# A change to a kernel

A Trainium2 kernel in raw Bass. Each change is traced through the code before it is run; then its result is given, and at the end why.

## The inputs

From the reference program:

~~~python
kernel_name = 'mk_xattn_ffn_d1_seqx_r8_073fe8'
~~~

The reference program's inputs, by name, type and shape:

~~~text
x: float32 [8, 128, 256]
ctx_512: float32 [8, 128, 64]
L0_xattn_Wq: float32 [256, 256]
L0_xattn_Wkv_expand: float32 [512, 64]
L0_xattn_Wout: float32 [256, 256]
L0_ffn_gate_weight: float32 [8, 256]
L0_ffn_gate_lora_A: float32 [16, 256]
L0_ffn_gate_lora_B: float32 [8, 16]
L0_ffn_gate_up_proj: float32 [8, 256, 256]
L0_ffn_down_proj: float32 [8, 128, 256]
L0_ffn_gup_lora_A: float32 [8, 16, 256]
L0_ffn_gup_lora_B: float32 [8, 256, 16]
L0_ffn_down_lora_A: float32 [8, 16, 128]
L0_ffn_down_lora_B: float32 [8, 256, 16]
~~~

## The kernel

This version passes the check below. Parts that the changes do not touch are left out, as marked.

~~~python
import concourse.bass as bass
# ... lines 2 to 7 stand in the diff
ALU = mybir.AluOpType
ACT = mybir.ActivationFunctionType
AX = mybir.AxisListType
def cross_attention_moe_kernel(nc, x, ctx_kv, Wq, Wkv, Wout, gate_w, gate_A, gate_B,
                               gate_up, down, gup_A, gup_B, down_A, down_B, out):
    P = 128
    B, S, H = x.shape
    L = ctx_kv.shape[2]
    HD = 16
    NH = H // HD
    E = gate_w.shape[0]
    R = gate_A.shape[0]
    I = down.shape[1]
    HC = H // P
    NT = B
    GT = 4
    NP = NT // 2
    PN = 2 * P
    NC = NH // 4
# ... lines 27 to 30 left out
    MASKED = -2.0 ** 127
# ... lines 32 to 38 stand in the diff
    SPARE = (7, 1)
# ... lines 40 to 45 stand in the diff
            return ctx.enter_context(nc.sbuf_tensor(name, shape, dt))
        def sem(name):
            return ctx.enter_context(nc.semaphore(name))
# ... lines 49 to 57 stand in the diff
        wkv_d = sb("wkv_d", [P, 2 * H])
        woT = sb("woT", [P, HC, H])
# ... lines 60 to 62 left out
        upB = sb("upB", [P, HC, E, 32])
        dnB = sb("dnB", [P, HC, E, 32])
# ... lines 65 to 70 stand in the diff
        ident = sb("ident", [P, P])
# ... lines 72 to 75 left out
        zero_col = sb("zero_col", [P, 1])
# ... lines 77 to 85 left out
        oT_sb = sb("oT_sb", [P, 4, P])
# ... lines 87 to 104 stand in the diff
        chosen = sb("chosen", [P, NT, E], BF16)
        ahead = [sb(f"ahead{g}", [P, len(GROUP[g]) + 1, E], BF16) for g in range(2)]
        tri = sb("tri", [P, P], BF16)
        ones = sb("ones", [P, P], BF16)
        slot = sb("slot", [P, NT, E])
        both = sb("both", [P, 2, NT])
        slot_sum = sb("slot_sum", [P, NT])
        index = sb("index", [P, 2, NT], U32)
        lsub = sb("lsub", [P, NT, E])
        lexp = sb("lexp", [P, NT, E])
        picked = sb("picked", [P, 2, NT, E])
# ... lines 116 to 118 left out
        wts = sb("wts", [P, 2, NT])
# ... lines 120 to 137 left out
        with ExitStack() as early:
            def sbe(name, shape, dt=F32):
                return early.enter_context(nc.sbuf_tensor(name, shape, dt))
            xhat = sbe("xhat", [P, 4, H])
# ... lines 142 to 149 stand in the diff
            q_f = sbe("q_f", [P, NC, NT * P])
# ... lines 151 to 156 stand in the diff
        X_BANK = lambda p: bank[(1, 4, 4, 7)[p]]
# ... lines 158 to 160 left out
        V_BANK = lambda g, k: bank[(4, 6)[k] if g else 6 + k]
# ... lines 162 to 172 stand in the diff
                c, j = divmod(n, 4)
                return w_up[:, c, j:E:4, :]
            return w_dn[:, n % 4:E:4, :]
# ... lines 176 to 182 stand in the diff
            if name not in made:
                made[name] = sem(name)
            return made[name]
# ... lines 186 to 189 left out
        out_v = out.rearrange("b s h -> s b h")
# ... lines 191 to 193 left out
        def _(sp):
# ... lines 195 to 211 left out
            sp.dma_start(gb_raw[:, :], gate_B).then_inc(ld["gate"], 16)
            sp.dma_start(gw_raw[:, :], gate_w).then_inc(ld["gate"], 16)
# ... lines 214 to 250 stand in the diff
            step = [0]
            def link(ins):
                step[0] += 1
                ins.then_inc(S_("pool_chain"), 1)
                pool.wait_ge(S_("pool_chain"), step[0])
# ... lines 256 to 304 left out
            for k in range(2):
                pool.iota(xrow1[:, :, k, H:H + 1].bitcast(I32), pattern=[[P, len(GROUP[1])], [0, 1]], base=TILES[1] * P + k * ROWS[1],
# ... lines 307 to 318 stand in the diff
                                            bounds_check=E * ROWS[g] - 1).then_inc(S_(f"x_scattered{g}"), 16)
            def gather_back(b):
                if b == 0:
                    pool.wait_ge(S_("y_stored"), 16 * TILES[0])
                    pool.wait_ge(S_("pv_done"), NT)
                for k in range(2):
                    pool.indirect_dma_start(yg[:, k, b, :], None, xs[0], bass.IndirectOffsetOnAxis(ap=index[:, k, b:b + 1], axis=0),
                                            bounds_check=E * ROWS[0] - 1).then_inc(y_back[b], 16)
            def scatter_tile(n):
# ... lines 328 to 334 stand in the diff
                j = T_ORDER[c]
# ... lines 336 to 338 left out
            for b in range(NT):
# ... lines 340 to 342 left out
                mask_chunk(b, 1)
# ... lines 344 to 365 stand in the diff
                act.activation(out_, in_, ACT.Copy, scale=scale).then_inc(S_(done), 1)
            act.dma_start(wkv_raw[:, :, :], wkv_v).then_inc(ld["wkv"], 16)
            act.dma_start(ctx_sb[:, 0:GT, :], ctx_v[:, 0:GT, :]).then_inc(ld["ctx0"], 16)
# ... lines 369 to 395 left out
            def values(g):
                act.wait_ge(S_("v_ones"), 1)
                for k in range(2):
# ... lines 399 to 407 stand in the diff
                w = (H, XW)[g]
                act.dma_start(rows, blank[:, None, 0:w].to_broadcast([P, hi - lo, w])).then_inc(S_(f"filled{g}"), 16)
# ... lines 410 to 426 left out
            def o_T_copy(b):
                act.wait_ge(S_("o_T"), b + 1)
                if b:
                    act.wait_ge(S_("o_out"), b)
                copy(o_T[:, :, :].rearrange("p a n -> p (a n)"), OT_BANK(b), "o_T_copied")
            def x2T_copy(t):
                act.wait_ge(S_("x2_T"), t + 1)
                copy(x2T[:, t, :, :], X2_BANK(t), "x2T_copied")
# ... lines 435 to 440 left out
            def x2_again(t):
                normalised(t, xrow1[:, t - GROUP[1][0], 1, 0:H], "x2hat_again")
            def x_copy(n):
# ... lines 444 to 450 stand in the diff
                    act.wait_ge(S_("gated_ready"), n - 1)
# ... lines 452 to 458 stand in the diff
            wq_copy()
# ... lines 460 to 473 left out
            for b in range(NT):
# ... lines 475 to 490 left out
                if b == 2:
                    input_copy(3)
# ... lines 493 to 499 stand in the diff
# ... lines 500 to 503 left out
                if b == GT:
# ... lines 505 to 550 stand in the diff
            def link(ins):
                step[0] += 1
                ins.then_inc(S_("dve_chain"), 1)
                dve.wait_ge(S_("dve_chain"), step[0])
# ... lines 555 to 604 left out
            def softmax_divide(b):
                dve.wait_ge(S_("on_ready"), b + 1)
                if b:
                    dve.wait_ge(S_("o_T"), b)
                dve.reciprocal(r_den[:, :, :], on[:, :, :, HD]).then_inc(S_("r_den_ready"), 1)
                dve.wait_ge(S_("r_den_ready"), b + 1)
                dve.tensor_tensor(o_heads, on[:, :, :, 0:HD], r_den[:, :, :, None].to_broadcast([P, 2, NH // 2, HD]), ALU.mult)\
                    .then_inc(S_("o_nat_ready"), 1)
            def residual(b):
                dve.wait_ge(S_("o_out"), b + 1)
                dve.tensor_tensor(x_sb[:, b, :], bank[7][:, 0:H], x_sb[:, b, :], ALU.add).then_inc(S_("x1_ready"), 1)
            def second_stats(b):
                dve.wait_ge(S_("x1_ready"), b + 1)
                norm_stats(1, b, "mv2_ready")
            def choose(r):
                ts = ROUTED[r]
                lo, hi, n = ts[0], ts[-1] + 1, len(ts)
# ... lines 622 to 624 left out
# ... lines 625 to 636 stand in the diff
                    j = t - GROUP[g][0]
                    ins = dve.tensor_tensor(ahead[g][:, j + 1, :], ahead[g][:, j, :], chosen[:, t, :], ALU.add)
                    if t == ts[-1]:
                        ins.then_inc(S_("chosen_ready"), 1)
                    else:
                        link(ins)
            def slots(r):
                ts = ROUTED[r]
# ... lines 645 to 651 stand in the diff
                dve.wait_ge(S_("slot_max"), r + 1)
                link(dve.tensor_tensor(both[:, 1, lo:hi], slot_sum[:, lo:hi], both[:, 0, lo:hi], ALU.subtract))
# ... lines 654 to 660 stand in the diff
# ... lines 661 to 672 left out
                dve.tensor_scalar(row_x[g][:, :], row_y[g][:, :], float(E * ROWS[g] + (SPARE[g] - 1) * P), None, ALU.min).then_inc(S_("tiles_mapped"), 1)
            def less_max(lo, hi):
# ... lines 675 to 684 stand in the diff
                for k in range(2):
                    link(dve.tensor_tensor(picked[:, k, lo:hi, :], picked[:, k, lo:hi, :], lexp[:, lo:hi, :], ALU.mult))
                link(dve.reduce_sum(e_two[:, :, lo:hi], picked[:, :, lo:hi, :], AX.X))
                link(dve.tensor_tensor(e_sum[:, lo:hi], e_two[:, 0, lo:hi], e_two[:, 1, lo:hi], ALU.add))
                link(dve.reciprocal(e_inv[:, lo:hi], e_sum[:, lo:hi]))
# ... lines 690 to 697 stand in the diff
                                         op0=ALU.mult, op1=ALU.add).then_inc(S_("out_ready"), 1)
            def gate(n):
                dve.wait_ge(S_("silu_ready"), n + 1)
                if n >= 2:
                    dve.wait_ge(S_("hT_ready"), n - 1)
                dve.tensor_tensor(h_f[:, n % 2, :], bank[2 + n % 2][:, I:2 * I], silu[:, n % 2, :], ALU.mult)\
# ... lines 704 to 712 stand in the diff
                    dve.wait_ge(S_("down_ready"), n - 1)
                dve.tensor_copy(hT[:, n % 2, :], bank[4][:, 0:P]).then_inc(S_("hT_copied"), 1)
            dve.memset(zero_col[:, :], 0.0).then_inc(S_("masks_made"), 1)
# ... lines 716 to 742 left out
            for b in range(NT):
# ... lines 744 to 751 left out
# ... lines 752 to 763 stand in the diff
# ... lines 764 to 774 left out
# ... lines 775 to 815 stand in the diff
        def _(pe):
            def products(out_, pairs, done=None, start=True, stop=True, **kw):
                for i, (a, m) in enumerate(pairs):
                    last = pe.matmul(out_, a, m, start=start and i == 0, stop=stop and i == len(pairs) - 1, **kw)
                if done:
                    last.then_inc(S_(done), 1)
# ... lines 822 to 969 left out
            def on_T(b):
# ... lines 971 to 973 left out
                else:
                    pe.wait_ge(S_("o_nat_ready"), b)
# ... lines 976 to 982 stand in the diff
            def o_T_(b):
                pe.wait_ge(S_("o_nat_ready"), b + 1)
# ... lines 985 to 992 stand in the diff
                    last = pe.transpose(OT_BANK(b)[:, ic * P:(ic + 1) * P],
                                        o_nat[:, :, :].rearrange("p h d -> p (h d)")[:, ic * P:(ic + 1) * P], ident[:, :])
                last.then_inc(S_("o_T"), 1)
            def out_proj(b):
                pe.wait_ge(S_("o_T_copied"), b + 1)
                if b:
                    pe.wait_ge(S_("x1_ready"), b)
                else:
                    pe.wait_ge(S_("xT_ready"), NP)
                products(bank[7][:, 0:H], [(o_T[:, ic, :], woT[:, ic, :]) for ic in range(HC)], "o_out")
            def x2_T(t):
                pe.wait_ge(S_("x2hat_ready"), t + 1)
                if t:
                    pe.wait_ge(S_("x2T_copied"), t)
                if t == GT - 1:
# ... lines 1008 to 1017 stand in the diff
                last.then_inc(S_("x2_T"), 1)
            def values(b):
                pe.wait_ge(S_("probs_ready"), NC * (b + 1))
                pe.wait_ge(S_("v_ready"), 2 * (b // GT + 1))
# ... lines 1022 to 1035 left out
                                         probsT[:, b % 2, 4 * j + c, :], start=True, stop=True)
# ... lines 1037 to 1044 stand in the diff
                    pe.wait_ge(S_("wr_ready"), 1)
                pe.wait_ge(S_("x2T_copied"), ROUTED[r][-1] + 1)
                for t in ROUTED[r]:
                    products(lg_at(t), [(x2T[:, t, ic, :], wr[:, ic, :]) for ic in range(HC)],
                             "lg_ready" if t == ROUTED[r][-1] else None)
            def positions(r):
# ... lines 1051 to 1074 stand in the diff
            columns = {}
            def gate_up(n):
                g = 0 if n < TILE0[1] else 1
                if n == TILE0[g]:
                    pe.wait_ge(S_("tiles_mapped"), g + 1)
                if n == 0:
# ... lines 1081 to 1092 stand in the diff
                    pe.wait_ge(S_("oT_copied"), NT)
                else:
                    pe.wait_ge(S_("hT_copied"), n)
                pe.transpose(bank[4][:, 0:P], h_f[:, n % 2, :], ident[:, :]).then_inc(S_("hT_ready"), 1)
            def down_step(n):
                pe.wait_ge(S_("hT_copied"), n + 1)
                if n == 0:
                    pe.wait_ge(S_("o_T_copied"), NT)
# ... lines 1101 to 1108 stand in the diff
            context_T(0)
# ... lines 1110 to 1133 left out
            for b in range(NT):
# ... lines 1135 to 1158 left out
                if b == 2:
                    x_T(3)
# ... lines 1161 to 1170 stand in the diff
# ... lines 1171 to 1182 left out
                if b == 3:
# ... lines 1184 to 1240 stand in the diff
        "L0_ffn_gup_lora_A", "L0_ffn_gup_lora_B", "L0_ffn_down_lora_A", "L0_ffn_down_lora_B"]
# ... lines 1242 to 1257 left out
~~~

## The check

Each version is built for the chip and then run in the instruction-level simulator with its race detector on. The run must end, and the outputs must be finite and agree with the reference within bounds. A version can fail by a data race, a semaphore race, a deadlock, NaN or inf, wrong values, a read of memory that it has not written, or a refusal by the build. The simulator fills memory that was never written with NaN and refuses most reads of bytes that still belong to an earlier tile. The race detector takes semaphore waits and drains, with what follows from them, as order. Queue order serves between TensorE's matmuls and transposes, except in the row-tile case below; on another engine it does not order a compute instruction's write after an earlier compute instruction's read, whatever the distance. It also counts as data races, when nothing orders them, two engines on one PSUM bank and 32-partition quadrant, reads included; two matmuls from different row tiles of one tiling mode into one bank and quadrant; and two Pool instructions in which different Q7 cores both read or both write the same 16 partitions, the cores being counted from each operand's start partition. A wait on an engine's compute instruction covers its earlier compute instructions. Most reads of SBUF or PSUM bytes last written under another tensor's name are refused, padding included.

## Change 1, to the kernel above

~~~diff
--- before.py
+++ after.py
@@ -2,6 +2,7 @@
 from concourse import mybir
 from contextlib import ExitStack
 F32 = mybir.dt.float32
+F32R = mybir.dt.float32r
 BF16 = mybir.dt.bfloat16
 I32 = mybir.dt.int32
 U32 = mybir.dt.uint32
@@ -32,7 +33,7 @@
     NM = (HC + 1) * E // 2
     T_ORDER = (2, 3, 0, 1)
     MERGE_BANK = lambda n: (4, 6, 7)[n % 3] if n < 6 else (4, 6)[n % 2]
-    ROUTED = ((0, 1, 2), (3, 4), (5, 6), (7,))
+    ROUTED = ((0, 1), (2, 3), (4, 5), (6,), (7,))
     GROUP = (range(0, 3), range(3, NT))
     ROWS = [len(g) * P for g in GROUP]
     TILES = [(2 * n + E * (P - 1)) // P for n in ROWS]
@@ -40,6 +41,9 @@
     TILE0 = (0, TILES[0])
     NTILE = sum(TILES)
     XW = 272
+    HIGHS = (0, 4, 1, 5, 2, 3, 6, 8, 9, 7, 10, 11)
+    HIGHS_AT = ((), (0,), (4, 1), (5,), (2,), (3,), (6,), (8,))
+    LOWS_AT = (0, 1, 2, 1, 1, 1, 1, 0)
     ctx = ExitStack()
     with ctx:
         def sb(name, shape, dt=F32):
@@ -49,9 +53,6 @@
         x_sb = sb("x_sb", [P, NT, H])
         ctx_sb = sb("ctx_sb", [P, NT, L])
         cT = sb("cT", [P, NT * P])
-        wo_raw = sb("wo_raw", [P, HC, H])
-        gw_raw = sb("gw_raw", [E, H])
-        ga_raw = sb("ga_raw", [R, H])
         gb_raw = sb("gb_raw", [E, R])
         gbT = sb("gbT", [R, E])
         wq_d = sb("wq_d", [P, HC, H])
@@ -65,6 +66,10 @@
         loraBT = sb("loraBT", [P, 2, 2, H])
         up_w = sb("up_w", [P, HC, E, 2 * I])
         dn_w = sb("dn_w", [P, E, H])
+        up_hi = sb("up_hi", [P, HC, E, 2 * I], F32R)
+        dn_hi = sb("dn_hi", [P, E, H], F32R)
+        up_lo = sb("up_lo", [P, HC, E, 2 * I], F32R)
+        dn_lo = sb("dn_lo", [P, E, H], F32R)
         probsT = sb("probsT", [P, 2, NH, P])
         yg = probsT[:, :, :, :].rearrange("p k h n -> p (k h n)").rearrange("p (k t c) -> p k t c", k=2, c=H)
         v_sb = sb("v_sb", [P, NT, NH, VW])
@@ -87,18 +92,14 @@
         r_den = sb("r_den", [P, 2, NH // 2])
         o_nat = sb("o_nat", [P, NH, HD])
         o_T = sb("o_T", [P, HC, P])
-        xrow0 = sb("xrow0", [P, len(GROUP[0]), H])
         xrow1 = sb("xrow1", [P, len(GROUP[1]), 2, XW])
         blank = sb("blank", [P, XW])
         dump = sb("dump", [P, TILES[1]], I32)
         y_row = sb("y_row", [P, TILES[1]], U32)
-        y_sb = sb("y_sb", [P, NTILE, H])
-        silu = sb("silu", [P, 2, P])
-        h_f = sb("h_f", [P, 2, P])
-        hT = sb("hT", [P, 2, P])
+        warm = sb("warm", [P, 1])
         lg = sb("lg", [P, NT, E])
         lmax = sb("lmax", [P, NT])
-        outranks = sb("outranks", [P, NT, E, 2 * E])
+        outranks = sb("outranks", [P, 2, E, 2 * E])
         earlier = sb("earlier", [P, E, E])
         upto = sb("upto", [1, E, E])
         rank = sb("rank", [P, NT, E])
@@ -142,8 +143,20 @@
             xT = sbe("xT", [P, 2, HC, PN])
             wq_raw = sbe("wq_raw", [P, HC, H])
             wkv_raw = sbe("wkv_raw", [P, 2 * HC, L])
-        x2T = sb("x2T", [P, NT, HC, P])
+            wo_raw = sbe("wo_raw", [P, HC, H])
+            gw_raw = sbe("gw_raw", [E, H])
+            ga_raw = sbe("ga_raw", [R, H])
+        with ExitStack() as early:
+            x2T = early.enter_context(nc.sbuf_tensor("x2T", [P, NT, HC, P], F32))
+        xh_hi = sb("xh_hi", [P, 3, HC, P], F32R)
+        xh_lo = sb("xh_lo", [P, 3, HC, P], F32R)
+        hT_hi = sb("hT_hi", [P, 2, P], F32R)
+        hT_lo = sb("hT_lo", [P, 2, P], F32R)
         xh = sb("xh", [P, 3, HC, P])
+        h_f = sb("h_f", [P, 2, P])
+        hT = sb("hT", [P, 2, P])
+        silu = sb("silu", [P, 2, P])
+        xrow0 = sb("xrow0", [P, len(GROUP[0]), H])
         with ExitStack() as early:
             def sbe(name, shape, dt=F32):
                 return early.enter_context(nc.sbuf_tensor(name, shape, dt))
@@ -151,6 +164,7 @@
             k_f = sbe("k_f", [P, NC, NT * P])
         xt = sb("xt", [P, NTILE, XW])
         rest_of_qk = sb("rest_of_qk", [P, 8 * P * 8 - NTILE * XW])
+        y_at = lambda n: xt[:, n, 0:H]
         xs = [nc.dram_tensor(f"xs{g}", (E * ROWS[g] + SPARE[g] * P, (H, XW)[g]), F32, kind="Internal").ap() for g in range(2)]
         ys1 = nc.dram_tensor("ys1", (TILES[1] * P + 2 * ROWS[1], H), F32, kind="Internal").ap()
         bank = [ctx.enter_context(nc.psum_tensor(f"bank{i}", [P, 512], F32)) for i in range(8)]
@@ -162,11 +176,12 @@
         S_BANK = lambda b, j: bank[j if b < 2 else j % 2]
         M_BANK = lambda b: bank[6][0:NH, PN:PN + P]
         OT_BANK = lambda b: bank[6 if b < NT - 2 else 5][:, 0:HC * P]
-        X2_BANK = lambda t: bank[0 if t == GT - 1 else 5][:, 0:HC * P].rearrange("p (a n) -> p a n", a=HC)
+        X2_BANK = lambda t: bank[0 if t in (3, 4, 5) else 5][:, 0:HC * P].rearrange("p (a n) -> p a n", a=HC)
         XT_BANK = lambda n: bank[7 if n >= TILE0[1] and n % 2 else 0][:, 0:HC * P].rearrange("p (a n) -> p a n", a=HC)
         lg_at = lambda t: bank[1][:, t * E:(t + 1) * E]
-        slot_at = lambda t: bank[1][:, (NT + t) * E:(NT + t + 1) * E]
-        count_at = lambda g: bank[1][0:1, (2 * NT + g) * E:(2 * NT + g + 1) * E]
+        call_of = lambda t: [t in r for r in ROUTED].index(True)
+        slot_at = lambda lo, hi: bank[1 if call_of(lo) < 2 else 7][:, (NT + lo) * E:(NT + hi) * E]
+        count_at = lambda g: bank[7 if g else 1][0:1, 2 * NT * E:(2 * NT + 1) * E]
         group_of = lambda t: 0 if t in GROUP[0] else 1
         def merge_slice(w_up, w_dn, n):
             if n < HC * E // 2:
@@ -176,7 +191,9 @@
         ld = {n: sem("ld_" + n) for n in ("x0", "x1", "x2", "x3", "ctx0", "ctx1", "wq", "wkv", "wo", "gate", "upA", "upB",
                                           "dnA", "dnB", "up0", "up1", "dn")}
         m_loaded = [sem(f"m_loaded{i}") for i in range(2)]
-        tile_loaded = [sem(f"tile_loaded{n}") for n in range(NTILE)]
+        load_of = lambda n: (n + 1) // 2 if n < TILES[0] else (TILES[0] + 1) // 2 + (n - TILES[0] + 1) // 2
+        loaded_with = [sum(load_of(m) == load_of(n) for m in range(NTILE)) for n in range(NTILE)]
+        tile_loaded = [sem(f"tile_loaded{k}") for k in range(load_of(NTILE - 1) + 1)]
         y_back = [sem(f"y_back{b}") for b in range(NT)]
         made = {}
         def S_(name):
@@ -214,37 +231,37 @@
             sp.dma_start(ga_raw[:, :], gate_A).then_inc(ld["gate"], 16)
             for b in range(1, NT):
                 load_max(b)
-            def load_tiles(g):
-                sp.wait_ge(S_("tiles_mapped"), g + 1)
-                sp.wait_ge(S_(f"x_scattered{g}"), 16 * 2 * len(GROUP[g]))
-                if g == 0:
-                    sp.wait_ge(S_("sT_ready"), NC * NT)
-                for i in range(TILES[g]):
+            def load_tiles(g, lo, hi):
+                if lo == 0:
+                    sp.wait_ge(S_("tiles_mapped"), g + 1)
+                    sp.wait_ge(S_(f"x_scattered{g}"), 16 * 2 * len(GROUP[g]))
+                    if g == 0:
+                        sp.wait_ge(S_("sT_ready"), NC * NT)
+                for i in range(lo, hi):
                     row = sp.value_load(row_x[g][0:1, i:i + 1], min_val=0, max_val=E * ROWS[g] + (SPARE[g] - 1) * P)
                     n = TILE0[g] + i
-                    sp.dma_start(xt[:, n, 0:(H, XW)[g]], xs[g][bass.ds(row, P), :]).then_inc(tile_loaded[n], 16)
+                    sp.dma_start(xt[:, n, 0:(H, XW)[g]], xs[g][bass.ds(row, P), :]).then_inc(tile_loaded[load_of(n)], 16)
             def store_tiles(lo, hi):
                 for n in range(lo, hi):
                     sp.wait_ge(S_("y_copied"), n + 1)
                     row = sp.value_load(row_x[0][0:1, n:n + 1], min_val=0, max_val=E * ROWS[0] + (SPARE[0] - 1) * P)
-                    sp.dma_start(xs[0][bass.ds(row, P), :], y_sb[:, n, :]).then_inc(S_("y_stored"), 16)
-            def store_out(b):
-                sp.wait_ge(S_("out_ready"), b + 1)
-                sp.dma_start(out_v[:, b, :], x_sb[:, b, :]).then_inc(S_("stored"), 16)
-            load_tiles(0)
-            store_tiles(0, 5)
-            load_tiles(1)
-            store_tiles(5, TILES[0])
-            for b in GROUP[0]:
-                store_out(b)
+                    sp.dma_start(xs[0][bass.ds(row, P), :], y_at(n)).then_inc(S_("y_stored"), 16)
+            load_tiles(0, 0, TILES[0])
+            store_tiles(0, 6)
+            load_tiles(1, 0, 6)
+            for i in range(6, TILES[0]):
+                load_tiles(1, i, i + 1)
+                store_tiles(i, i + 1)
+            load_tiles(1, TILES[0], TILES[1])
             sp.wait_ge(S_("y_scattered"), 16 * TILES[1])
             sp.wait_ge(S_("pv_done"), NT)
             for b in GROUP[1]:
                 j = b - GROUP[1][0]
                 sp.dma_start(yg[:, :, b, :], ys1[TILES[1] * P:, :].rearrange("(k j p) c -> j p k c", k=2, p=P)[j])\
                     .then_inc(y_back[b], 16)
-            for b in GROUP[1]:
-                store_out(b)
+            for n, b in enumerate(GROUP[1]):
+                sp.wait_ge(S_("out_ready"), n + 1)
+                sp.dma_start(out_v[:, b, :], x_sb[:, b, :]).then_inc(S_("stored"), 16)
             sp.wait_ge(S_("stored"), 16 * NT)
         @block.gpsimd
         def _(pool):
@@ -307,12 +324,20 @@
                           channel_multiplier=1).then_inc(S_("dest_made"), 1)
             pool.wait_ge(S_("dest_made"), 2)
             pool.wait_ge(S_("router_consts"), 11)
-            def scatter_rows(t):
+            lows = [0]
+            def merge_lows(count):
+                for i in range(lows[0], lows[0] + count):
+                    n = HIGHS[i]
+                    pool.wait_ge(S_("highs_ready"), i + 1)
+                    pool.tensor_tensor(merge_slice(up_lo, dn_lo, n), merge_slice(up_w, dn_w, n),
+                                       merge_slice(up_hi, dn_hi, n).bitcast(F32), ALU.subtract).then_inc(S_("lows_ready"), 1)
+                lows[0] += count
+            def scatter_rows(t, ks=(0, 1)):
                 g = group_of(t)
-                pool.wait_ge(S_("slots_ready"), 1 + [t in r for r in ROUTED].index(True))
+                pool.wait_ge(S_("slots_ready"), 1 + call_of(t))
                 if t == GROUP[g][0]:
                     pool.wait_ge(S_(f"filled{g}"), 16 * (1 + g))
-                for k in range(2):
+                for k in ks:
                     pool.wait_ge(S_("x2hat_ready" if g == 0 or k == 0 else "x2hat_again"), t + 1 if g == 0 or k == 0 else t - 2)
                     row = xrow0[:, t, :] if g == 0 else xrow1[:, t - GROUP[1][0], k, :]
                     pool.indirect_dma_start(xs[g], bass.IndirectOffsetOnAxis(ap=index[:, k, t:t + 1], axis=0), row, None,
@@ -328,7 +353,7 @@
                 pool.wait_ge(S_("y_copied"), n + 1)
                 i = n - TILE0[1]
                 pool.wait_ge(S_("y_row_ready"), i + 1)
-                pool.indirect_dma_start(ys1, bass.IndirectOffsetOnAxis(ap=y_row[:, i:i + 1], axis=0), y_sb[:, n, :],
+                pool.indirect_dma_start(ys1, bass.IndirectOffsetOnAxis(ap=y_row[:, i:i + 1], axis=0), y_at(n),
                                         None, bounds_check=TILES[1] * P + 2 * ROWS[1] - 1).then_inc(S_("y_scattered"), 16)
             def mask_chunk(b, c):
                 pool.wait_ge(S_("exp_done"), NC * b + c + 1)
@@ -344,22 +369,35 @@
                 if b >= 3 and b != GT + 2:
                     normaliser(1, b - 3, b - 2, "mv2_ready", b - 2)
                 if b == NT - 1:
-                    scatter_rows(0)
+                    scatter_rows(2)
                 mask_chunk(b, 2)
                 mask_chunk(b, 3)
+                if b == GT + 2:
+                    scatter_rows(0)
+                    scatter_rows(1)
                 if b == 0:
                     normaliser(0, 6, 8, "mv1_ready", 8)
-            scatter_rows(1)
+                merge_lows(LOWS_AT[b])
             normaliser(1, 5, 6, "mv2_ready", 6)
-            scatter_rows(2)
+            scatter_rows(3, (0,))
             normaliser(1, 6, 7, "mv2_ready", 7)
+            scatter_rows(3, (1,))
             normaliser(1, 7, 8, "mv2_ready", 8)
-            for t in GROUP[1]:
+            for t in range(4, NT):
                 scatter_rows(t)
+            merge_lows(5)
             for i in range(TILES[1]):
                 scatter_tile(TILE0[1] + i)
-                if 1 <= i < 4:
-                    gather_back(i - 1)
+                if 12 <= i < 15:
+                    gather_back(i - 12)
+            for b in GROUP[0]:
+                for k in range(2):
+                    pool.wait_ge(S_("y_weighed"), 2 * b + k + 1)
+                    ins = pool.tensor_tensor(x_sb[:, b, :], yg[:, k, b, :], x_sb[:, b, :], ALU.add)
+                    if k == 0:
+                        link(ins)
+                    else:
+                        ins.then_inc(S_("early_ready"), 1)
         @block.scalar
         def _(act):
             def copy(out_, in_, done, scale=1.0):
@@ -399,9 +437,9 @@
                     act.wait_ge(S_(f"v_proj_{k}"), g + 1)
                     copy(v_sb[:, g * GT + k:(g + 1) * GT:2, :, 0:HD],
                          V_BANK(g, k)[:, :].rearrange("p (t h d) -> p t h d", t=2, d=HD), "v_ready")
-            def exp_logits(lo, hi, n):
-                act.wait_ge(S_("lsub_ready"), n)
-                act.activation(lexp[:, lo:hi, :], lsub[:, lo:hi, :], ACT.Exp).then_inc(S_("lexp_ready"), 1)
+            def merge_high(n):
+                act.wait_ge(S_("merged"), n + 1)
+                copy(merge_slice(up_hi, dn_hi, n), merge_slice(up_w, dn_w, n), "highs_ready")
             def fill(g, lo, hi):
                 act.wait_ge(S_("blank_made"), 1)
                 rows = xs[g][lo * P:hi * P, :].rearrange("(r p) c -> p r c", p=P)
@@ -444,7 +482,15 @@
                 act.wait_ge(S_("xt_T"), n + 1)
                 if n >= 3:
                     act.wait_ge(S_("gu_ready"), n - 2)
-                copy(xh[:, n % 3, :, :], XT_BANK(n), "xt_copied")
+                if n < TILE0[1]:
+                    copy(xh[:, n % 3, :, :], XT_BANK(n), "xt_copied")
+                else:
+                    copy(xh_hi[:, n % 3, :, :], XT_BANK(n), "xt_copied")
+            def hT_high(n):
+                act.wait_ge(S_("hT_ready"), n + 1)
+                if n >= TILE0[1] + 2:
+                    act.wait_ge(S_("down_ready"), n - 1)
+                copy(hT_hi[:, n % 2, :], bank[4][:, 0:P], "hT_high")
             def silu_step(n):
                 act.wait_ge(S_("gu_ready"), n + 1)
                 if n >= 2:
@@ -452,7 +498,7 @@
                 act.activation(silu[:, n % 2, :], bank[2 + n % 2][:, 0:I], ACT.Silu).then_inc(S_("silu_ready"), 1)
             def y_copy(n):
                 act.wait_ge(S_("down_ready"), n + 1)
-                copy(y_sb[:, n, :], bank[6][:, 0:H], "y_copied")
+                copy(y_at(n), bank[6][:, 0:H], "y_copied")
             wkv_copy(0)
             context_copy(0)
             input_copy(0)
@@ -493,7 +539,7 @@
                     context_copy(3)
                 if b >= 2:
                     o_T_copy(b - 2)
-                if b >= GT:
+                if GT <= b < NT - 1:
                     x2T_copy(b - GT)
                 exp_chunk(b, 2)
                 exp_chunk(b, 3)
@@ -505,46 +551,70 @@
                     values(1)
                 if 3 <= b < NT - 1:
                     x2_normalise(b - 3)
+                if b == GT + 2:
+                    x2T_copy(3)
+                for n in HIGHS_AT[b]:
+                    merge_high(n)
                 if b == 0:
                     fill(0, 0, E * len(GROUP[0]) + SPARE[0])
                 if b in (2, 4):
                     half = E * len(GROUP[1]) // 2
                     fill(1, *((0, half) if b == 2 else (half, 2 * half + 1)))
+            act.activation(warm[:, :], zero_col[:, :], ACT.Silu).then_inc(S_("warm_made"), 1)
+            o_T_copy(NT - 2)
             x2_normalise(4)
-            o_T_copy(NT - 2)
+            x2_again(3)
             x2T_copy(4)
             x2_normalise(5)
             oT_copy(NT - 1)
-            exp_logits(0, 3, 1)
-            x2_again(3)
+            x2T_copy(5)
             x_copy(0)
-            x2T_copy(5)
             o_T_copy(NT - 1)
             x2_normalise(6)
             x_copy(1)
             silu_step(0)
             x2_again(4)
-            for s in range(NTILE):
-                if s == 0:
-                    x2T_copy(6)
+            x2T_copy(6)
+            for s in range(TILE0[1]):
+                if s == 1:
                     x2_normalise(7)
                 if s == 2:
                     x2T_copy(7)
-                if s + 2 < NTILE and s + 2 != TILE0[1] and s + 2 != TILE0[1] + 1:
+                if s + 2 < TILE0[1]:
                     x_copy(s + 2)
-                if s + 1 < NTILE and s + 1 != TILE0[1]:
+                if s + 1 < TILE0[1]:
                     silu_step(s + 1)
-                if s in (1, 2, 3):
+                if s:
+                    y_copy(s - 1)
+                if s == 0:
+                    x2_again(5)
+                if s in (2, 3):
                     x2_again(4 + s)
-                if s >= 1 and s != TILE0[1]:
+                if 5 <= s < 9:
+                    merge_high(HIGHS[s + 3])
+            y_copy(TILE0[1] - 1)
+            x_copy(TILE0[1])
+            x_copy(TILE0[1] + 1)
+            silu_step(TILE0[1])
+            for s in range(TILE0[1], NTILE):
+                hT_high(s)
+                if s + 2 < NTILE:
+                    x_copy(s + 2)
+                if s + 1 < NTILE:
+                    silu_step(s + 1)
+                if s > TILE0[1]:
                     y_copy(s - 1)
-                if s == TILE0[1] - 1:
-                    y_copy(s)
-                    x_copy(s + 1)
-                    x_copy(s + 2)
-                    silu_step(s + 1)
             y_copy(NTILE - 1)
-            exp_logits(3, NT, 2)
+            act.wait_ge(S_("lsub_ready"), 1)
+            act.activation(lexp[:, :, :], lsub[:, :, :], ACT.Exp).then_inc(S_("lexp_ready"), 1)
+            act.wait_ge(S_("weights_ready"), 1)
+            for b in GROUP[0]:
+                act.wait_ge(y_back[b], 32)
+                for k in range(2):
+                    act.activation(yg[:, k, b, :], yg[:, k, b, :], ACT.Copy, scale=wts[:, k, b:b + 1]).then_inc(S_("y_weighed"), 1)
+            for n, b in enumerate(GROUP[0]):
+                act.wait_ge(S_("early_ready"), n + 1)
+                act.dma_start(out_v[:, b, :], x_sb[:, b, :]).then_inc(S_("stored"), 16)
         @block.vector
         def _(dve):
             step = [0]
@@ -625,12 +695,12 @@
                 link(dve.tensor_copy(lg[:, lo:hi, :], bank[1][:, lo * E:hi * E].rearrange("p (t e) -> p t e", e=E)))
                 other = lg[:, lo:hi, None, :].to_broadcast([P, n, E, E])
                 own = lg[:, lo:hi, :, None].to_broadcast([P, n, E, E])
-                dve.tensor_tensor(outranks[:, lo:hi, :, 0:E], other, own, ALU.is_gt).then_inc(S_("above_made"), 1)
-                link(dve.tensor_tensor(outranks[:, lo:hi, :, E:2 * E], other, own, ALU.is_equal))
-                link(dve.tensor_tensor(outranks[:, lo:hi, :, E:2 * E], outranks[:, lo:hi, :, E:2 * E],
+                dve.tensor_tensor(outranks[:, 0:n, :, 0:E], other, own, ALU.is_gt).then_inc(S_("above_made"), 1)
+                link(dve.tensor_tensor(outranks[:, 0:n, :, E:2 * E], other, own, ALU.is_equal))
+                link(dve.tensor_tensor(outranks[:, 0:n, :, E:2 * E], outranks[:, 0:n, :, E:2 * E],
                                        earlier[:, None, :, :].to_broadcast([P, n, E, E]), ALU.mult))
                 dve.wait_ge(S_("above_made"), r + 1)
-                link(dve.reduce_sum(rank[:, lo:hi, :], outranks[:, lo:hi, :, :], AX.X))
+                link(dve.reduce_sum(rank[:, lo:hi, :], outranks[:, 0:n, :, :], AX.X))
                 link(dve.tensor_scalar(chosen[:, lo:hi, :], rank[:, lo:hi, :], 1.5, None, ALU.is_lt))
                 for t in ts:
                     g = group_of(t)
@@ -645,7 +715,7 @@
                 lo, hi, n = ts[0], ts[-1] + 1, len(ts)
                 dve.wait_ge(S_("pos_ready"), r + 1)
                 dve.wait_ge(S_("chosen_ready"), r + 1)
-                link(dve.tensor_tensor(slot[:, lo:hi, :], bank[1][:, (NT + lo) * E:(NT + hi) * E].rearrange("p (t e) -> p t e", e=E),
+                link(dve.tensor_tensor(slot[:, lo:hi, :], slot_at(lo, hi).rearrange("p (t e) -> p t e", e=E),
                                        chosen[:, lo:hi, :], ALU.mult))
                 dve.reduce_max(both[:, 0, lo:hi], slot[:, lo:hi, :], AX.X).then_inc(S_("slot_max"), 1)
                 link(dve.reduce_sum(slot_sum[:, lo:hi], slot[:, lo:hi, :], AX.X))
@@ -654,7 +724,7 @@
                 dve.tensor_scalar(index[:, :, lo:hi], both[:, :, lo:hi], -1.0, None, ALU.add).then_inc(S_("slots_ready"), 1)
             def map_tiles(g):
                 n, m = TILES[g], len(GROUP[g])
-                dve.wait_ge(S_("pos_ready"), len(ROUTED) if g else 1)
+                dve.wait_ge(S_("pos_ready"), len(ROUTED) if g else 2)
                 link(dve.tensor_tensor(over[g][:, :, :], count_at(g)[:, :, None].to_broadcast([1, E, m]), full[g][:, :, :], ALU.is_gt))
                 link(dve.reduce_sum(n_tiles[:, :], over[g][:, :, :], AX.X))
                 dve.tensor_scalar(skip[:, :], n_tiles[:, :], -float(P), float(ROWS[g]), ALU.mult, ALU.add)\
@@ -675,10 +745,10 @@
                 link(dve.reduce_max(lmax[:, lo:hi], lg[:, lo:hi, :], AX.X))
                 dve.tensor_tensor(lsub[:, lo:hi, :], lg[:, lo:hi, :], lmax[:, lo:hi, None].to_broadcast([P, hi - lo, E]), ALU.subtract)\
                     .then_inc(S_("lsub_ready"), 1)
-            def pair_weights(lo, hi, nth, r):
+            def pair_weights(lo, hi):
                 n = hi - lo
-                dve.wait_ge(S_("lexp_ready"), nth)
-                dve.wait_ge(S_("slots_ready"), r)
+                dve.wait_ge(S_("lexp_ready"), 1)
+                dve.wait_ge(S_("slots_ready"), len(ROUTED))
                 for k in range(2):
                     link(dve.tensor_tensor(picked[:, k, lo:hi, :], slot[:, lo:hi, :],
                                            both[:, k, lo:hi, None].to_broadcast([P, n, E]), ALU.is_equal))
@@ -690,8 +760,8 @@
                 dve.tensor_tensor(wts[:, :, lo:hi], e_two[:, :, lo:hi], e_inv[:, None, lo:hi].to_broadcast([P, 2, n]), ALU.mult)\
                     .then_inc(S_("weights_ready"), 1)
             def add_pair(b):
-                dve.wait_ge(S_("weights_ready"), 1 + group_of(b))
-                dve.wait_ge(y_back[b], 32 if group_of(b) == 0 else 16)
+                dve.wait_ge(S_("weights_ready"), 1)
+                dve.wait_ge(y_back[b], 16)
                 link(dve.scalar_tensor_tensor(out=x_sb[:, b, :], in0=yg[:, 0, b, :], scalar=wts[:, 0, b:b + 1], in1=x_sb[:, b, :],
                                               op0=ALU.mult, op1=ALU.add))
                 dve.scalar_tensor_tensor(out=x_sb[:, b, :], in0=yg[:, 1, b, :], scalar=wts[:, 1, b:b + 1], in1=x_sb[:, b, :],
@@ -704,9 +774,21 @@
                     .then_inc(S_("gated_ready"), 1)
             def row_of_y(n):
                 i = n - TILE0[1]
-                dve.wait_ge(tile_loaded[n], 16)
+                dve.wait_ge(tile_loaded[load_of(n)], 16 * loaded_with[n])
                 dve.tensor_tensor(y_row[:, i:i + 1], xt[:, n, H:H + 1].bitcast(I32), dump[:, i:i + 1], ALU.max)\
                     .then_inc(S_("y_row_ready"), 1)
+            def x_low(n):
+                dve.wait_ge(S_("xt_copied"), n + 1)
+                if n >= TILE0[1] + 3:
+                    dve.wait_ge(S_("gu_ready"), n - 2)
+                dve.tensor_tensor(xh_lo[:, n % 3, :, :], XT_BANK(n), xh_hi[:, n % 3, :, :].bitcast(F32), ALU.subtract)\
+                    .then_inc(S_("x_low"), 1)
+            def hT_low(n):
+                dve.wait_ge(S_("hT_high"), n - TILE0[1] + 1)
+                if n >= TILE0[1] + 2:
+                    dve.wait_ge(S_("down_ready"), n - 1)
+                dve.tensor_tensor(hT_lo[:, n % 2, :], bank[4][:, 0:P], hT_hi[:, n % 2, :].bitcast(F32), ALU.subtract)\
+                    .then_inc(S_("hT_copied"), 1)
             def hT_copy(n):
                 dve.wait_ge(S_("hT_ready"), n + 1)
                 if n >= 2:
@@ -752,12 +834,17 @@
                 if b >= 3 and b < NT - 1:
                     residual(b - 3)
                     second_stats(b - 3)
+                if b == GT + 2:
+                    choose(0)
                 if b == NT - 1:
-                    choose(0)
-                    slots(0)
-                    map_tiles(0)
+                    choose(1)
                     residual(GT)
                     second_stats(GT)
+                    slots(1)
+                    softmax_divide(b - 1)
+                    map_tiles(0)
+                    residual(NT - 3)
+                    second_stats(NT - 3)
                 if b + 2 < NT:
                     max_chunk(b + 2, 2)
                     max_chunk(b + 2, 3)
@@ -775,41 +862,44 @@
                 if b > GT:
                     merge(2 * b - 4)
                     merge(2 * b - 3)
-                if b >= 1:
+                if b == GT + 2:
+                    slots(0)
+                if 1 <= b < NT - 1:
                     softmax_divide(b - 1)
-            residual(NT - 3)
-            second_stats(NT - 3)
-            less_max(0, 3)
-            softmax_divide(NT - 1)
             residual(NT - 2)
             second_stats(NT - 2)
-            choose(1)
+            softmax_divide(NT - 1)
+            choose(2)
             residual(NT - 1)
             second_stats(NT - 1)
-            slots(1)
             gate(0)
-            for s in range(NTILE):
+            slots(2)
+            for s in range(TILE0[1]):
                 hT_copy(s)
-                if s >= TILE0[1]:
-                    row_of_y(s)
+                if s + 1 < TILE0[1]:
+                    gate(s + 1)
+                if s == 0:
+                    choose(3)
+                if s == 1:
+                    slots(3)
+                if s == 2:
+                    choose(4)
+                if s == 4:
+                    slots(4)
+                    map_tiles(1)
+                if s == 7:
+                    less_max(0, NT)
+            x_low(TILE0[1])
+            x_low(TILE0[1] + 1)
+            gate(TILE0[1])
+            for s in range(TILE0[1], NTILE):
+                hT_low(s)
+                if s + 2 < NTILE:
+                    x_low(s + 2)
                 if s + 1 < NTILE:
                     gate(s + 1)
-                if s == 0:
-                    choose(2)
-                if s == 1:
-                    slots(2)
-                if s == 3:
-                    choose(3)
-                if s == 4:
-                    slots(3)
-                    map_tiles(1)
-                if s == 6:
-                    pair_weights(0, 3, 1, 1)
-                if s == 8:
-                    less_max(3, NT)
-                if TILE0[1] + 5 <= s < TILE0[1] + 8:
-                    add_pair(s - TILE0[1] - 5)
-            pair_weights(3, NT, 2, len(ROUTED))
+                row_of_y(s)
+            pair_weights(0, NT)
             for b in GROUP[1]:
                 add_pair(b)
         @block.tensor
@@ -976,7 +1066,9 @@
                 if b == 1:
                     pe.wait_ge(S_("cT_lo"), NP)
                 if b >= 3:
-                    pe.wait_ge(S_("x2T_copied"), GT + 1 if b == NT - 1 else min(b - 2, GT - 1))
+                    pe.wait_ge(S_("x2T_copied"), min(b - 2, GT - 1))
+                if b == NT - 1:
+                    pe.wait_ge(S_("o_T_copied"), NT - 1)
                 for c in range(4):
                     last = pe.transpose(bank[5][:, c * P:(c + 1) * P], oT_sb[:, c, :], ident[:, :])
                 last.then_inc(S_("on_ready"), 1)
@@ -985,8 +1077,6 @@
                 pe.wait_ge(S_("mT_copied"), min(b + 4, NT))
                 if b == NT - 3:
                     pe.wait_ge(S_("merged"), 2 * b)
-                if b == NT - 1:
-                    pe.wait_ge(S_("x2T_copied"), 6)
                 if b:
                     pe.wait_ge(S_("o_T_copied"), b)
                 for ic in range(HC):
@@ -1008,10 +1098,8 @@
                     pe.wait_ge(S_("max_done"), NC * NT)
                 elif t < GT - 1:
                     pe.wait_ge(S_("o_nat_ready"), t + 3)
-                else:
-                    pe.wait_ge(S_("o_T_copied"), NT if t > 5 else NT - 1)
-                    if t == 5:
-                        pe.wait_ge(S_("o_nat_ready"), NT)
+                elif t == 6:
+                    pe.wait_ge(S_("o_T_copied"), NT)
                 row = xrow0[:, t, :] if t in GROUP[0] else xrow1[:, t - GROUP[1][0], 0, :]
                 for ic in range(HC):
                     last = pe.transpose(X2_BANK(t)[:, ic, :], row[:, ic * P:(ic + 1) * P], ident[:, :])
@@ -1037,8 +1125,8 @@
                 last.then_inc(S_("pv_done"), 1)
             def logits(r):
                 if r:
-                    pe.wait_ge(S_("slots_ready"), r)
-                    if r == 1:
+                    pe.wait_ge(S_("chosen_ready"), r)
+                    if r == 2:
                         pe.wait_ge(S_("tiles_mapped"), 1)
                 else:
                     pe.wait_ge(S_("max_done"), NC * NT)
@@ -1051,24 +1139,26 @@
                 pe.wait_ge(S_("chosen_ready"), r + 1)
                 if r == 0:
                     pe.wait_ge(S_("router_consts"), 11)
+                if r == 2:
+                    pe.wait_ge(S_("x1_ready"), NT)
                 for t in ROUTED[r]:
                     g = group_of(t)
                     j = t - GROUP[g][0]
                     closes = t == GROUP[g][-1]
-                    products(slot_at(t), [(tri[:, :], chosen[:, t, :]), (ones[:, :], ahead[g][:, j, :])],
-                             "pos_ready" if t == ROUTED[r][-1] and not closes else None)
+                    products(slot_at(t, t + 1), [(tri[:, :], chosen[:, t, :]), (ones[:, :], ahead[g][:, j, :])],
+                             "pos_ready" if t == ROUTED[r][-1] and t != NT - 1 else None)
                     if closes:
-                        products(count_at(g), [(ones[:, 0:1], ahead[g][:, j + 1, :])], "pos_ready")
+                        products(count_at(g), [(ones[:, 0:1], ahead[g][:, j + 1, :])], "pos_ready" if t == NT - 1 else None)
             def tile_T(n):
-                pe.wait_ge(tile_loaded[n], 16)
+                pe.wait_ge(tile_loaded[load_of(n)], 16 * loaded_with[n])
                 if n == 0:
-                    pe.wait_ge(S_("x2T_copied"), GT)
+                    pe.wait_ge(S_("x2T_copied"), 6)
+                elif n <= TILE0[1]:
+                    pe.wait_ge(S_("xt_copied"), n)
                 elif n == TILE0[1] + 1:
-                    pe.wait_ge(S_("x1_ready"), NT)
-                elif n < TILE0[1] + 1:
-                    pe.wait_ge(S_("xt_copied"), n)
+                    pe.wait_ge(S_("tiles_mapped"), 2)
                 else:
-                    pe.wait_ge(S_("xt_copied"), n - 1)
+                    pe.wait_ge(S_("x_low"), n - 1 - TILE0[1])
                 for ic in range(HC):
                     last = pe.transpose(XT_BANK(n)[:, ic, :], xt[:, n, ic * P:(ic + 1) * P], ident[:, :])
                 last.then_inc(S_("xt_T"), 1)
@@ -1081,12 +1171,19 @@
                     pe.wait_ge(S_("merged"), NM)
                     pe.wait_ge(S_("exp_done"), NC * NT)
                 columns[n] = pe.value_load(w_at[g][0:1, n - TILE0[g]:n - TILE0[g] + 1], min_val=0, max_val=(E - 1) * H)
-                pe.wait_ge(S_("xt_copied"), n + 1)
                 if n >= 2:
                     pe.wait_ge(S_("gated_ready"), n - 1)
-                products(bank[2 + n % 2][:, 0:2 * I],
-                         [(xh[:, n % 3, ic, :], up_w[:, ic, :, :].rearrange("p e o -> p (e o)")[:, bass.ds(columns[n], 2 * I)])
-                          for ic in range(HC)], "gu_ready")
+                picked = lambda w, ic: w[:, ic, :, :].rearrange("p e o -> p (e o)")[:, bass.ds(columns[n], 2 * I)]
+                if g == 0:
+                    pe.wait_ge(S_("xt_copied"), n + 1)
+                    products(bank[2 + n % 2][:, 0:2 * I], [(xh[:, n % 3, ic, :], picked(up_w, ic)) for ic in range(HC)], "gu_ready")
+                else:
+                    if n == TILE0[1]:
+                        pe.wait_ge(S_("lows_ready"), NM)
+                    pe.wait_ge(S_("x_low"), n - TILE0[1] + 1)
+                    products(bank[2 + n % 2][:, 0:2 * I],
+                             [(a[:, n % 3, ic, :], picked(w, ic)) for ic in range(HC)
+                              for a, w in ((xh_hi, up_hi), (xh_hi, up_lo), (xh_lo, up_hi))], "gu_ready")
             def hidden_T(n):
                 pe.wait_ge(S_("gated_ready"), n + 1)
                 if n == 0:
@@ -1101,8 +1198,12 @@
                     pe.wait_ge(S_("mT_copied"), NT)
                 else:
                     pe.wait_ge(S_("y_copied"), n)
-                products(bank[6][:, 0:H], [(hT[:, n % 2, :], dn_w[:, :, :].rearrange("p e h -> p (e h)")[:, bass.ds(columns[n], H)])],
-                         "down_ready")
+                picked = lambda w: w[:, :, :].rearrange("p e h -> p (e h)")[:, bass.ds(columns[n], H)]
+                if n < TILE0[1]:
+                    products(bank[6][:, 0:H], [(hT[:, n % 2, :], picked(dn_w))], "down_ready")
+                else:
+                    products(bank[6][:, 0:H], [(a[:, n % 2, :], picked(w)) for a, w in
+                                               ((hT_hi, dn_hi), (hT_hi, dn_lo), (hT_lo, dn_hi))], "down_ready")
             pe.wait_ge(S_("ident_made"), 1)
             pe.wait_ge(ld["wkv"], 16)
             wkv_T(0)
@@ -1161,10 +1262,14 @@
                     context_T(3)
                 if GT <= b < NT - 1:
                     x2_T(b - GT)
+                if b == GT + 2:
+                    logits(0)
                 if b == NT - 1:
-                    positions(0)
+                    positions(1)
                 if b >= 2:
                     o_T_(b - 2)
+                if b == NT - 1:
+                    on_T(b - 1)
                 scores(b + 2 if b + 2 < NT else None, (2, 3), b, (0, 1))
                 if b == 0:
                     pe.wait_ge(ld["upA"], 64)
@@ -1184,57 +1289,66 @@
                     k_proj(3)
                 if b == GT:
                     v_proj(1)
+                if b == NT - 1:
+                    out_proj(NT - 3)
+                    o_T_(NT - 2)
                 if b > GT:
                     pe.wait_ge(S_("oT_copied"), b)
                     pe.wait_ge(S_("mT_copied"), min(b + 2, NT))
                     pe.wait_ge(S_("o_T_copied"), b - 1)
                     lora_products(range(2 * b - 4, 2 * b - 2))
                 if b == GT + 2:
-                    logits(0)
-                if b >= 2:
+                    positions(0)
+                if 2 <= b < NT - 1:
                     out_proj(b - 2)
-                if b >= 1:
+                if 1 <= b < NT - 1:
                     on_T(b - 1)
                 if b == GT + 2:
                     x2_T(GT - 1)
-            o_T_(NT - 2)
+                    logits(1)
             x2_T(4)
+            out_proj(NT - 2)
             values(NT - 1)
-            out_proj(NT - 2)
-            logits(1)
+            x2_T(5)
             on_T(NT - 1)
             tile_T(0)
-            x2_T(5)
+            logits(2)
             o_T_(NT - 1)
-            positions(1)
-            tile_T(1)
             gate_up(0)
             out_proj(NT - 1)
+            tile_T(1)
             x2_T(6)
-            for s in range(NTILE):
-                last_of_group = s == TILE0[1] - 1
+            positions(2)
+            for s in range(TILE0[1]):
                 if s == 2:
                     x2_T(7)
-                if s + 2 < NTILE and s + 2 not in (TILE0[1], TILE0[1] + 1):
+                if s == 4:
+                    positions(4)
+                if s + 2 < TILE0[1]:
                     tile_T(s + 2)
-                if s == 1:
-                    logits(2)
-                if s + 1 < NTILE and not last_of_group:
+                if s == 0:
+                    logits(3)
+                if s + 1 < TILE0[1]:
                     gate_up(s + 1)
                 if s == 2:
-                    positions(2)
-                if s == 3:
-                    logits(3)
-                if s == 5:
+                    logits(4)
+                hidden_T(s)
+                if s:
+                    down_step(s - 1)
+                if s == 1:
                     positions(3)
+            down_step(TILE0[1] - 1)
+            tile_T(TILE0[1])
+            tile_T(TILE0[1] + 1)
+            gate_up(TILE0[1])
+            for s in range(TILE0[1], NTILE):
+                if s + 1 < NTILE:
+                    gate_up(s + 1)
                 hidden_T(s)
-                if s and s != TILE0[1]:
+                if s + 2 < NTILE:
+                    tile_T(s + 2)
+                if s > TILE0[1]:
                     down_step(s - 1)
-                if last_of_group:
-                    down_step(s)
-                    tile_T(s + 1)
-                    tile_T(s + 2)
-                    gate_up(s + 1)
             down_step(NTILE - 1)
 _INS = ["x", "ctx_512", "L0_xattn_Wq", "L0_xattn_Wkv_expand", "L0_xattn_Wout", "L0_ffn_gate_weight",
         "L0_ffn_gate_lora_A", "L0_ffn_gate_lora_B", "L0_ffn_gate_up_proj", "L0_ffn_down_proj",
~~~

### Trace

1. Hunks in order.
   - F32R is added.
   - ROUTED goes from four calls to five. HIGHS, HIGHS_AT and LOWS_AT are new.
   - `wo_raw`, `gw_raw` and `ga_raw` move into the first early scope. `up_hi/lo` and `dn_hi/lo` are new. `y_sb` goes, and `outranks` shrinks to 2 tiles.
   - x2T becomes early, with `xh_hi/lo` and `hT_hi/lo` laid over it. `y_at(n)` is `xt[:, n, 0:H]`.
   - X2_BANK, `slot_at` and `count_at` move between banks 0, 1, 5 and 7.
   - `tile_loaded` is shared by two tiles.
   - SP interleaves loads and stores. Pool forms the lows and adds group 0's outputs. ACT forms the highs, weighs group 0 and stores it.
   - DVE gets `x_low` and `hT_low`. choose and slots calls move.
   - PE waits change in `on_T`, `o_T_`, `x2_T`, `logits`, `positions`, `tile_T` and `gate_up`. Group 1 uses three F32R products.

2. Sizes. NT=8 and `x2T` spans 8192 bytes with HC=2, H=256. NM=12 gives E=8. TILES are 1784//128=13 and 2296//128=17, so NTILE=30. HIGHS holds 12 distinct numbers. HIGHS_AT gives 8 of them, and `5 <= s < 9` gives HIGHS[8..11]. LOWS_AT sums to 7 and `merge_lows(5)` makes 12, matching `lows_ready` NM.

3. Space. The new weights add 49152 bytes. `y_sb` frees 30720 and `outranks` 6144, and the overlays free more. Many allocations are left out, so no total can be formed.

4. Overlays. x2T takes 0..8192, and `xh_hi` 3072 + `xh_lo` 3072 + hT 1024 + 1024 is exactly 8192. Could `x_copy(13)` overwrite x2T before `logits(4)` has read it? It waits for `xt_T` 14. `tile_T(13)` follows all logits on PE, and a wait on an engine's compute instruction covers its earlier compute instructions. `x_low(13)` waits for `xt_copied` 14. Both are ordered. `xrow0[:,0]` falls on `ga_raw`, whose readers are left out; nothing is concluded there.

5. Shared load semaphores. Tile 0 has index 0, tiles 1 and 2 share 1, and 11 and 12 share 6. Tile 13 has 7 alone, and 28 and 29 share 15. `16 * loaded_with[n]` is 16 or 32, the full count of both DMAs, so no partial count is trusted. SP loads group 1's tiles 0..6 before it waits for `y_copied` 7. Group 0's loop needs no group 1 tile, so no cycle shows.

6. Group 1 loop.
   - First trip, s=13: PE runs gate_up(14), hidden_T(13), tile_T(15). `tile_T(15)` into bank 7 waits for `x_low` 1, which is tile 13's subtraction, the bank's last reader. `hT_low(13)` waits for `hT_high` 1.
   - Middle, s=20: `x_copy(22)` waits for `gu_ready` 20 (tile 19, same slot mod 3). `down_step(19)` waits for `hT_copied` 20 and `y_copied` 19, both produced in the previous trips.
   - Last, s=29: the tile, gate_up and silu steps are guarded off, and `down_step(29)` follows.
   - `tile_T(13)` writes bank 7 over the slots and count area. `down_step(12)` waited for `hT_copied` 13, which follows `map_tiles(1)` on DVE, so that closes.

7. `y_at(n)` overwrites `xt` columns 0..255 after `down_ready` n+1, behind `tile_T(n)`. `row_of_y` reads column 256, so the bytes are disjoint.

8. Tail. ACT waits for `weights_ready` 1 and `y_back[b]` 32, and weighs `yg`. Pool waits 2b+k+1, with `link` between its two adds. ACT stores at `early_ready`. SP stores five tiles on `out_ready` 1..5, and `stored` reaches 128. The counts agree.

9. Router calls through bank 1. In PE iteration b=6 the order is `logits(0)`, ..., `positions(0)`, `out_proj(4)`, `on_T(5)`, `x2_T(3)`, `logits(1)`. `lg_at` is bank 1 always, and `slot_at(0..1)` is bank 1 because `call_of(lo) < 2`. DVE in b=6 runs `residual(3)`, `second_stats(3)`, `choose(0)`, later `merge(8)`, `merge(9)`, `slots(0)`, `softmax_divide(5)`. `slots(0)` reads bank 1 columns 64..79 after `pos_ready` 1. Does anything hold `logits(1)`, which writes bank 1 columns 16..31, until that read ends?

10. Waits of `logits(1)`: `chosen_ready` 1, then `x2T_copied` 4. The old line was `pe.wait_ge(S_("slots_ready"), r)`, which did cover the slot read. `chosen_ready` 1 is raised inside `choose(0)`, before `slots(0)`, so it does not.

11. The PE instructions between, for a hidden order. `out_proj(4)` waits for `o_T_copied` 5 (ACT) and `x1_ready` 4 (`residual(3)`, before choose). `on_T(5)` waits for `o_nat_ready` 5 (`softmax_divide(4)`, DVE b=5) and `x2T_copied` 3; two or three of its lines are left out. `x2_T(3)` waits for `x2hat_ready` 4, `x2T_copied` 3 and `max_done` 32, whose last chunks belong to b=5. After `slots(0)` in DVE's b=6 only `softmax_divide(5)` remains, raising `o_nat_ready` 6, and PE first needs that value in b=7.

12. `x2T_copied` 4 is ACT's copy of `x2_T(3)`, behind `x2_normalise(3)`, whose statistics come from `second_stats(3)`, again ahead of `slots(0)`. Neither printed line on that path waits for `slots_ready` or `slot_max`. The step that finishes tile 3's normaliser is left out, but DVE prints everything between `slots(0)` and the end of b=6. It can hardly be there.

13. Consequence. PE's write and DVE's read share bank 1 and all four quadrants, with different columns. The Trainium skill's PSUM page says different addresses in one bank and quadrant still collide, and the check counts them unordered as a race.

14. Other calls. `positions(1)` waits for `chosen_ready` 2, which DVE raises after `slots(0)`. `logits(2)` adds `tiles_mapped` 1, after `slots(1)`. From r=2 on, slots sit in bank 7, so `logits(3)` and `logits(4)` need only `chosen_ready`. The gap is at r=1 alone.

15. Weighing. Loop counts, overlays and the group 1 pipeline hold in the printed lines. The one uncovered pair is the DVE read in `slots(0)` against the PE write in `logits(1)`. The check would be expected to report it as a PSUM bank conflict on any schedule, unless a left-out wait orders them.

Verdict before the run: it fails with a data race (chance of passing: 22 in 100).

### Result

The version failed with a data race.

~~~text
PsumBankConflict: PSUM bank conflict (core 0): PE WRITE(bank1) and the earlier DVE READ(bank1) both use PSUM bank 1, partitions 0-31, and nothing orders them: the earlier instruction is DVE instruction #124 and engine PE is only synchronized with DVE instructions through #121.
Prior Instruction I-1976 : DVE TensorTensor wait:S[chosen_ready]>=1 out=[dt.float32@slot_set:[[64, 128], [1, 16]]] in=[dt.float32@bank1_set+64:[[512, 128], [1, 16]], dt.bfloat16@chosen_set:[[64, 128], [1, 16]]] op=AluOpType.mult  update:S[dve_chain]++1
Current Instruction I-3264 :  PE Matmult wait:S[x2T_copied]>=4 out=[dt.float32@bank1_set+16:[[512, 128], [1, 8]]] in=[dt.float32@wr_set:[[16, 128], [1, 8]], dt.float32@x2T_set+512:[[2048, 128], [1, 128]]] start_tensor_calc=True stop_tensor_calc=False tile_size=(128, 128) tile_position=(0, 0) 
~~~

## Trying a fix

Steps 9 to 13 found it. DVE #124, reading `bank1_set+64`, is the `slot` multiply of `slots(0)`; PE's write at `bank1_set+16` is the first matmul of `logits(1)`, where `chosen_ready` replaced `slots_ready`. Restoring that wait only for r=1 supplies the order.

~~~diff
--- before.py
+++ after.py
@@ -1127,4 +1127,6 @@
                 if r:
                     pe.wait_ge(S_("chosen_ready"), r)
+                    if r == 1:
+                        pe.wait_ge(S_("slots_ready"), 1)
                     if r == 2:
                         pe.wait_ge(S_("tiles_mapped"), 1)
~~~

`slots_ready` 1 comes from the last instruction of `slots(0)`, behind the bank 1 read. `slots(0)` needs `pos_ready` 1 and the products of merges 8 and 9, all issued by PE before `logits(1)`, so no cycle shows. Later calls have `tiles_mapped` 1, bank 7 or a later `chosen_ready`. The risk is a second fault in the large change, such as an overlay or an F32R product, hidden until now. Chance of passing: 66 in 100.

The patched version passed the check.

The run confirms that PE's `logits(1)` now follows DVE's read in `slots(0)`; it was simulated, not run on a chip. The patch cures the fault and keeps the change. It gives up the overlap of `logits(1)` with `slots(0)`, since `slots_ready` 1 comes from that call's last instruction, after the bank read. No other printed call needs the same mending. The hidden fault that the forecast feared did not show in this check.

## Why change 1 failed

The deciding rule is in the check and on the Trainium skill's PSUM page: two engines' accesses to one bank and quadrant conflict even at different columns when nothing orders them. In the first kernel `pe.wait_ge(S_("slots_ready"), r)` held PE until the slot read was over.

A run on a chip could go wrong if the two accesses overlapped: the page gives status 1004 and wrong data read. That overlap was not run.

The trace in hindsight. The forecast before the first run was right and reached the real cause. Steps 9 to 13 decided it, step 10 above all.

Step 3 is false: "`outranks` 6144". The tensor drops six tiles of E × 2E = 128 floats, 512 bytes each, so 3072 bytes are freed.

Step 12 rested on left-out lines and a guess, "It can hardly be there"; the message's #121 settles that no such order exists. The lines missing from `on_T` in step 11 are settled likewise. Step 14's claim that the gap is at r = 1 alone fits the patched version, which adds a wait only there and passed.

To carry over. When a wait is moved to an earlier semaphore, list every access by the other engine to the shared PSUM bank that the old wait also covered, at other columns too, and check that each one still in that bank has an order.
